# A change to a kernel

A Trainium2 kernel in raw Bass. Each change is traced through the code before it is run; then its result is given, and at the end why.

## The inputs

From the reference program:

~~~python
kernel_name = 'mk_cond_resid_d4_seqx_r4_29bfe0'
~~~

The reference program's inputs, by name, type and shape:

~~~text
x: float32 [64, 64, 256]
cond_1024: float32 [64, 256]
L0_cond_Wq: float32 [256, 256]
L0_cond_bq: float32 [256]
L0_cond_Wk_is: float32 [256, 256]
L0_cond_bk_is: float32 [256]
L0_cond_Wv_is: float32 [256, 256]
L0_cond_bv_is: float32 [256]
L0_cond_Wg: float32 [256, 1024]
L0_cond_bg: float32 [1024]
L0_cond_Wk_cs: float32 [256, 256]
L0_cond_bk_cs: float32 [256]
L0_cond_Wv_cs: float32 [256, 256]
L0_cond_bv_cs: float32 [256]
L0_cond_Wo_is: float32 [256, 256]
L0_cond_bo_is: float32 [256]
L0_cond_Wo_cs: float32 [256, 256]
L0_cond_bo_cs: float32 [256]
L0_cond_Wgate: float32 [512, 256]
L0_cond_bgate: float32 [256]
L0_cond_W1: float32 [256, 1024]
L0_cond_b1: float32 [1024]
L0_cond_W2: float32 [1024, 256]
L0_cond_b2: float32 [256]
L0_cond_ln1_g: float32 [256]
L0_cond_ln1_b: float32 [256]
L0_cond_ln2_g: float32 [256]
L0_cond_ln2_b: float32 [256]
L0_cond_Wout: float32 [256, 256]
L0_cond_bout: float32 [256]
L1_cond_Wx: float32 [256, 256]
L1_cond_Wh: float32 [256, 256]
L1_cond_b: float32 [256]
L2_cond_Wx: float32 [256, 1024]
L2_cond_Wh: float32 [256, 1024]
L2_cond_b: float32 [1024]
L3_cond_conv_b: float32 [256]
L3_cond_Wp: float32 [256, 128]
L3_cond_bp: float32 [128]
L3_cond_Ws: float32 [256, 64]
L3_cond_bs: float32 [64]
L3_cond_A_log: float32 [64]
L3_cond_dt_log: float32 [64]
L3_cond_Wo: float32 [64, 256]
L3_cond_bo: float32 [256]
~~~

## The kernel

This version passes the check below. Parts that the changes do not touch are left out, as marked.

~~~python
from contextlib import ExitStack
import concourse.bass as bass
from concourse import mybir
ALU = mybir.AluOpType
ACT = mybir.ActivationFunctionType
AX = mybir.AxisListType
F32 = mybir.dt.float32
BF16 = mybir.dt.bfloat16
P = 128
B, T, D = 64, 64, 256
H, DH, NK = 16, 16, 4
KT = D // P
HG = P // DH
CB = 8
CN = CB * T
NCH = B // CB
PAIRS = CB // 2
# ... lines 18 to 23 left out
def cond_resid_kernel(nc, a, out):
    ctx = ExitStack()
    with ctx:
        def sem(name):
            return ctx.enter_context(nc.semaphore(name))
        arena = ctx.enter_context(nc.sbuf_tensor("arena", [P, 52800], F32))
        psum = ctx.enter_context(nc.psum_tensor("psum", [P, 8, 512], F32))
        taken = [0]
        def carve(*dims):
            n = 1
            for d in dims:
                n *= d
            v = arena[:, taken[0]:taken[0] + n]
            taken[0] += n
            assert taken[0] <= 52800, taken[0]
            names = "abcd"[:len(dims)]
            if len(dims) == 1:
                return v
# ... lines 42 to 48 stand in the diff
        w_is = carve(KT, 2 * D)
        w_cs = carve(KT, 2 * D)
        w1 = carve(KT, FF)
# ... lines 52 to 59 left out
        kcsT = carve(KT, B, NK)
        kcs_bd = carve(KT, HG, CB * NK)
        vcs_rep = carve(PAIRS, D)
        vcs_bd = carve(PAIRS, D)
        v_bd = carve(CB, H // 2, 2, DH)
        e = carve(2 * 512)
        pT = carve(2 * PAIRS, P)
        contexts = carve(2 * KT, CN)
# ... lines 68 to 75 left out
        ffT = carve(KT, CN)
        hT = carve(FT, CN)
        xres = carve(KT, CN)
# ... lines 79 to 81 left out
        assert taken[0] <= overlay
        taken[0] = overlay
        zT, qT, kT = carve(KT, CN), carve(KT, CN), carve(KT, CN)
        k_bd = carve(KT, HG, CN)
# ... lines 86 to 91 left out
        condT = z_nat[:, 0, 0:KT * B].rearrange("p (k n) -> p k n", k=KT)
        gtT = z_nat[:, 1:3, :].rearrange("p a b -> p (a b)").rearrange("p (j k b) -> p j k b", j=NK, k=KT)
        vcs_nat = lnb[0:B]
        mask_f = x1_res[:, 1, 0:T]
        c_is, c_cs = cols[:, 32:34], cols[:, 34:36]
# ... lines 97 to 104 stand in the diff
        def col(name, k):
            c = COL[name] + k
            return cols[:, c:c + 1]
# ... lines 108 to 197 left out
        def count(value):
            return max(value, 0) if isinstance(value, int) else value
        def apart(eng):
            eng.sem_inc(passed, 1)
        def diag_rows(h):
            return slice(h * DH, (h + 1) * DH)
        kp = "(k p) n -> p k n"
        loads = []
        loads.append((wq, a["L0_cond_Wq"].rearrange(kp, p=P)))
        loads.append((wk, a["L0_cond_Wk_is"].rearrange(kp, p=P)))
        loads.append((wv, a["L0_cond_Wv_is"].rearrange(kp, p=P)))
        loads.append((zT, a["xT"].rearrange(kp, p=P)[:, :, 0:CN]))
        loads.append((cols[:, 0:NCOLS], a["cols0"]))
        first_loads, loads = loads, []
        loads.append((condT, a["condT"].rearrange(kp, p=P)))
        loads.append((wg, a["L0_cond_Wg"].rearrange(kp, p=P)))
        loads.append((bgc, a["bg_cols"]))
        loads.append((wvcs, a["L0_cond_Wv_cs"].rearrange(kp, p=P)))
        loads.append((wkcs, a["L0_cond_Wk_cs"].rearrange(kp, p=P)))
        loads.append((mask_f, a["mask"]))
        loads.append((hmask, a["hmask"]))
        loads.append((ident, a["ident"]))
        loads.append((vmask, a["vmask"]))
        cond_loads, loads = loads, []
        loads.append((w_is[:, :, 0:D], a["L0_cond_Wo_is"].rearrange(kp, p=P)))
        loads.append((w_cs[:, :, 0:D], a["L0_cond_Wo_cs"].rearrange(kp, p=P)))
        loads.append((wog_is, a["Wo_isT"].rearrange(kp, p=P)))
        loads.append((wog_cs, a["Wo_csT"].rearrange(kp, p=P)))
        loads.append((wgate, a["L0_cond_Wgate"].rearrange(kp, p=P)))
        gate_loads, loads = loads, []
        loads.append((w1, a["L0_cond_W1"].rearrange(kp, p=P)))
        loads.append((w2, a["L0_cond_W2"].rearrange(kp, p=P)))
        loads.append((wout, a["L0_cond_Wout"].rearrange(kp, p=P)))
        loads.append((ln1_g_row, a["L0_cond_ln1_g"].partition_broadcast(P)))
        loads.append((x1_b_row, a["L0_cond_ln1_b"].partition_broadcast(P)))
        loads.append((x1_res[:, 0, :], a["L0_cond_b2"].partition_broadcast(P)))
        loads.append((bias3[:, 2 * D:3 * D], a["L0_cond_bgate"].partition_broadcast(P)))
        LD_W = 16 * len(loads)
        LD_GATE = 16 * len(gate_loads)
# ... lines 237 to 255 stand in the diff
        cc, fc, ig, tc, h2n = carve(P), carve(P), carve(P), carve(P), carve(P)
        brow = carve(5 * D)
        bparts = carve(5 * D // 2).bitcast(BF16)
        bpart = carve(5 * D // 2).bitcast(BF16)
        ones = carve(B // 2).bitcast(BF16)
# ... lines 261 to 273 stand in the diff
        bpart_done = sem("bpart_done")
        brest_done = sem("brest_done")
# ... lines 276 to 288 left out
        tc_done = sem("tc_done")
        h2_done = sem("h2_done")
# ... lines 291 to 302 stand in the diff
        cvt_ps = sem("cvt_ps")
        cvt_done = sem("cvt_done")
# ... lines 305 to 311 left out
        v_done = sem("v_done")
        col3 = sem("col3")
# ... lines 314 to 330 stand in the diff
                step(t, t % 2)
            with eng.Fori(2, T // 2 - 1) as i:
# ... lines 333 to 338 left out
        def since(t, begin):
            return not isinstance(t, int) or t >= begin
        def sp_tail(sp):
            def load(landed, dst, src):
                sp.dma_start(dst, src).then_inc(landed, 16)
            sp.wait_ge(pv_ps, PAIRS * NCH)
            load(ld_bias, brow[:, 0:D], a["L1_cond_b"].partition_broadcast(P))
            load(ld_bias, brow[:, D:5 * D], a["L2_cond_b"].partition_broadcast(P))
            load(ld2, wx1, a["L1_cond_Wx"].rearrange(kp, p=P))
            load(ld2, wh1, a["L1_cond_Wh"].rearrange(kp, p=P))
            load(ld2, h1T, a["condT"].rearrange(kp, p=P))
            load(ld2, h2T, a["condT"].rearrange(kp, p=P))
            for k in range(KT):
# ... lines 352 to 394 stand in the diff
                return [psum[64 * h:64 * h + 64, bank, 0:n] for h in range(2)]
            def l1_x(t, r):
                pe.wait_ge(x1s_done, t + 1)
                pe.wait_ge(h1_done, count(t - 1))
                for h, o in enumerate(halves(r, P)):
                    mm(o, ones, bparts[:, h * P:(h + 1) * P], start=True, stop=False)
                for k in range(KT):
                    for h, o in enumerate(halves(r, P)):
                        mm(o, x1s[r][:, k, :], wx1[:, k, h * P:(h + 1) * P], start=False, stop=False)
            def l1_h(t, r):
                pe.wait_ge(h1t_done, t)
                for k in range(KT):
                    for h, o in enumerate(halves(r, P)):
                        x = mm(o, h1T[:, k, :], wh1[:, k, h * P:(h + 1) * P], start=False, stop=k == 1)
                x.then_inc(a1_ps, 1)
            def l2_part(r, k, src, w):
                for h in range(2):
                    x = mm(psum[64 * h:64 * h + 64, 2 + r, :], src[:, k, :], w[:, k, :, h * P:(h + 1) * P],
                           start=False, stop=w is wh2 and k == 1)
                return x
            def l2_bias(t, r):
                pe.wait_ge(x2_done, t + 1)
                pe.wait_ge(g_done, count(t - 1))
                bp = bparts[:, D:5 * D].rearrange("p (g n) -> p g n", g=4)
                for h in range(2):
                    mm(psum[64 * h:64 * h + 64, 2 + r, :], ones, bp[:, :, h * P:(h + 1) * P], start=True, stop=False)
# ... lines 421 to 424 left out
            def turn_h1(t):
# ... lines 426 to 428 left out
                pe.transpose(psum[:, 4, 0:P], h1n, ident).then_inc(h1t_ps, 1)
            def turn_h2(t):
                pe.wait_ge(h2_done, t + 1)
# ... lines 432 to 451 stand in the diff
                if before(t, T - 1):
                    turn_h1(t + 1)
                if before(t, T):
                    l2_part(r, 1, x2s[r], wx2)
                if since(t, 1):
# ... lines 457 to 462 stand in the diff
            l1_x(0, 0)
            l1_h(0, 0)
# ... lines 465 to 502 stand in the diff
                    n = 4 * j + g
                    h, i = g // 2, g % 2
                    pe.wait_ge(cvt_done, count(2 * (n - 1)))
                    for b in range(4):
                        q = h * 32 + j * CB + i * 4 + b
                        x = pe.transpose(psum[:, n % 2, b * P:(b + 1) * P], conv[:, :, q], ident)
# ... lines 509 to 511 left out
                if j > 1:
                    out_rows(4 * (j - 2) + 3)
# ... lines 514 to 520 stand in the diff
                            x = mm(psum[64 * h:64 * h + 64, 6 + w, :], wp[:, k, w * NS:(w + 1) * NS],
                                   cvT[h][:, k, :], start=k == 0, stop=k == 1)
# ... lines 523 to 525 left out
        def dve_tail(dve):
            tt = dve.tensor_tensor
            def cell(t):
# ... lines 529 to 531 left out
                tt(fc, ifo[:, 1, :], cc, ALU.mult).then_inc(fc_done, 1)
                dve.wait_ge(g_done, t + 1)
                tt(ig, ifo[:, 0, :], gg, ALU.mult).then_inc(ig_done, 1)
                dve.wait_ge(fc_done, t + 1)
                dve.wait_ge(ig_done, t + 1)
                tt(cc, fc, ig, ALU.add).then_inc(c_done, 1)
# ... lines 538 to 542 left out
            def layer1_out(t, r):
                dve.wait_ge(a2_ps, count(t - 1))
                dve.wait_ge(x3_done, count(t - 1))
                dve.wait_ge(x1s_done, t + 1)
                tt(x2s[r], h1T_ps, x1s[r], ALU.add).then_inc(x2_done, 1)
            def hidden(t, r):
                dve.wait_ge(tc_done, t + 1)
                dve.wait_ge(h2t_ps, t)
                tt(h2n, ifo[:, 2, :], tc, ALU.mult).then_inc(h2_done, 1)
                dve.wait_ge(h2t_ps, t + 1)
# ... lines 553 to 559 stand in the diff
            def step(t, r):
                if since(t, 1):
                    cell(t - 1)
                if before(t, T - 1):
                    copy_h1(t + 1)
                if since(t, 1):
# ... lines 566 to 575 stand in the diff
                                  ).then_inc(u_done, 1)
            dve.wait_ge(col3, 1)
            dve.scalar_tensor_tensor(out=cols3[:, 9:11], in0=cols3[:, 3:5], scalar=0.0, in1=cols3[:, 7:9],
                                     op0=ALU.max, op1=ALU.add).then_inc(col3, 1)
            dve.wait_ge(col3, 2)
            tt(cols3[:, 11:12], cols3[:, 9:10], cols3[:, 10:11], ALU.mult).then_inc(col3, 1)
            dve.wait_ge(col3, 3)
            dve.tensor_scalar(cols3[:, 12:13], cols3[:, 11:12], -1.0, 1.0, ALU.mult, ALU.add
                              ).then_inc(col3, 1)
            dve.wait_ge(u_ps, 4)
            dd = decay_data.rearrange("p (b t) -> p b t", t=T)
            dve.memset(dd, 1.0).then_inc(col3, 1)
            dve.wait_ge(col3, 5)
# ... lines 589 to 597 stand in the diff
                dve.wait_ge(ln_done, j + 1)
                dve.scalar_tensor_tensor(out=bt[:, r, :], in0=bt[:, r, :], scalar=0.0, in1=soft[:, r, :], op0=ALU.max,
                                         op1=ALU.add).then_inc(sp_done, 1)
            def drive(j):
                dve.wait_ge(sp_done, j + 1)
                dve.scalar_tensor_tensor(out=u[:, j, :], in0=u[:, j, :], scalar=cols3[:, 10:11], in1=bt[:, j % 2, :],
                                         op0=ALU.mult, op1=ALU.mult).then_inc(v_done, 1)
            def scan(j):
                dve.wait_ge(v_done, j + 1)
                dve.wait_ge(col3, 7)
                dve.wait_ge(yy_done, count(j - 1))
                dve.tensor_tensor_scan(st3[:, j % 2, :], decay_data, u[:, j, :], 0.0, ALU.mult, ALU.add
                                       ).then_inc(scan_done, 1)
            def read_out(j):
                dve.wait_ge(scan_done, j + 1)
# ... lines 613 to 663 stand in the diff
                a2 = psum[:, 2 + r, :].rearrange("p (g n) -> p g n", g=4)
                act.wait_ge(a2_ps, t + 1)
                act.wait_ge(h2_done, t)
                ac(ifo, a2[:, 0:3], ACT.Sigmoid).then_inc(ifo_done, 1)
                ac(gg, a2[:, 3], ACT.Tanh).then_inc(g_done, 1)
            def layer1(t, r):
                act.wait_ge(a1_ps, t + 1)
                act.wait_ge(h1t_ps, t)
                ac(h1n, psum[:, r, 0:P], ACT.Tanh).then_inc(h1_done, 1)
# ... lines 673 to 683 stand in the diff
                if before(t, T - 1):
# ... lines 685 to 707 stand in the diff
                act.wait_ge(sp_done, count(j - 1))
                log_part(soft[:, r, :], bt[:, r, :], j + 1).then_inc(ln_done, 1)
# ... lines 710 to 726 stand in the diff
                stage(t, t % 2)
            keep(0, 0)
            with pool.Fori(2, T // 2) as i:
                stage(2 * i, 0)
                keep(2 * i - 3, 1)
                stage(2 * i + 1, 1)
# ... lines 733 to 743 stand in the diff
            step(0, None, 1)
            step(1, 0, 2)
            with eng.Fori(2, NCH - 1) as c:
# ... lines 747 to 750 left out
        def _(sp):
            def load(landed, dst, src):
                sp.dma_start(dst, src).then_inc(landed, 16)
            def load_zt(n):
                sp.wait_ge(v_ps, 2 * n)
                apart(sp)
                load(ld_zt, zT, a["xT"].rearrange(kp, p=P)[:, :, bass.ds(n * CN, CN)])
            def load_vcs(c):
                apart(sp)
                src = vcs_dram.rearrange("j (i s) n -> s j i n", s=2)[:, :, bass.ds(c * PAIRS, PAIRS), :]
                for half in range(2):
                    for j in range(NK):
                        sp.dma_start(vcs_rep[64 * half + j:64 * half + 64:NK],
                                     src[half, j].unsqueeze(0).broadcast_to([H, PAIRS, D])).then_inc(ld_vcs, 16)
            def spread_k(c):
                sp.wait_ge(zero_done, 1)
                apart(sp)
                sp.wait_ge(kt_done, KT * (c + 1))
                apart(sp)
                sp.wait_ge(scores_ps, PAIRS * c)
                for h in range(HG):
                    sp.dma_start(k_bd[diag_rows(h), :, h, :], kT[diag_rows(h)]).then_inc(ld_kbd, 16)
            for dst, dram in first_loads:
                load(ld_first, dst, dram)
            for dst, dram in cond_loads:
                load(ld_cond, dst, dram)
            spread_k(0)
            for dst, dram in gate_loads:
                load(ld_gate, dst, dram)
            sp.wait_ge(vcs_done, NK)
            sp.dma_start(vcs_dram.rearrange("j b n -> b j n"), vcs_nat).then_inc(st_vcs, 16)
            sp.wait_ge(st_vcs, 16)
            load_vcs(0)
            load_zt(1)
            for dst, dram in loads:
                load(ld_w, dst, dram)
            def step(c, q, n):
                if n is not None and since(n, 2):
                    load_zt(n)
                if q is not None:
                    sp.wait_ge(iz_done, PAIRS * q)
                    apart(sp)
                    load(ld_zn, z_nat, a["x_nat"].rearrange("(c i p) n -> c p i n", i=PAIRS, p=P)[q])
                    sp.wait_ge(xout_done, KT * q)
                    apart(sp)
                    load(ld_xr, xres, a["xT"].rearrange(kp, p=P)[:, :, bass.ds(q * CN, CN)])
                if n is not None:
                    sp.wait_ge(vcsbd_done, n)
# ... lines 799 to 803 left out
        def _(pe):
            mm = pe.matmul
# ... lines 806 to 839 left out
            def bias_rows():
# ... lines 841 to 843 left out
                for i, c_ in enumerate((c_is, c_cs)):
                    for k in range(KT):
                        x = mm(psum[:, 7, i * D + k * P:i * D + (k + 1) * P], c_[:, k:k + 1].broadcast_to([P, P]),
                               ident, start=True, stop=True)
# ... lines 848 to 903 left out
            def transposes(c, p):
# ... lines 905 to 910 left out
                pe.transpose(cspT_ps, cs_e.rearrange("p a b -> p (a b)"), ident).then_inc(pt_ps, 1)
# ... lines 912 to 929 left out
            def project(q, i, nq):
# ... lines 931 to 937 left out
                if i >= 2:
                    pe.wait_ge(abias_done, count(PAIRS * q + i - 1))
                bank = 4 + 2 * (i % 2)
# ... lines 941 to 957 left out
            def ff_up(q, i):
# ... lines 959 to 963 left out
                if i >= 4:
                    pe.wait_ge(gelu_done, count(FT * q + i - 3))
# ... lines 966 to 1059 left out
        def layer_norm(dve, q, ks):
# ... lines 1061 to 1066 left out
            dve.tensor_scalar(ve, mv[:, :, 1], EPS, None, ALU.add).then_inc(ves, 1)
# ... lines 1068 to 1072 left out
        def _(dve):
            tt, ts = dve.tensor_tensor, dve.tensor_scalar
            def setup():
                dve.wait_ge(ld_cond, LD_COND)
                dve.tensor_copy(mask_l[:], ident[:, 0:T]).then_inc(mask_done, 1)
                dve.tensor_copy(mask_r[:], mask_f).then_inc(mask_done, 1)
                dve.wait_ge(gt_ps, 1)
                tt(gtT.rearrange("p j k b -> p (j k) b"), psum[:, 6, :].rearrange("p (a b) -> p a b", b=B),
                   bgc.unsqueeze(2).broadcast_to([P, NK * KT, B]), ALU.add).then_inc(gt_done, 1)
# ... lines 1082 to 1086 left out
                for g in range(KT):
                    ts(kcsT[:, g].rearrange("p b j -> p j b"),
                       psum[:, 7, g * 256:(g + 1) * 256].rearrange("p (j b) -> p j b", b=B),
                       col("bk_cs", g), None, ALU.add).then_inc(kcs_done, 1)
            def gate_weights():
# ... lines 1092 to 1096 left out
                tt(c_is, psum[:, 6, 0:2], cols[:, COL["bo_is"]:COL["bo_is"] + 2], ALU.add).then_inc(cst_done, 1)
                tt(c_cs, psum[:, 6, 2:4], cols[:, COL["bo_cs"]:COL["bo_cs"] + 2], ALU.add).then_inc(cst_done, 1)
            def bias_rows():
                dve.wait_ge(ld_w, LD_W)
                tt(x1_b_row, x1_b_row, x1_res[:, 0, :], ALU.add).then_inc(half_done, 1)
# ... lines 1102 to 1106 left out
            def qkv(n):
                dve.wait_ge(scores_ps, PAIRS * n)
                for g in range(KT):
                    dve.wait_ge(kq_ps, 4 * n + 3 + g)
                    ts(qT[:, g, :], psum[:, 6 + g, :], col("bq", g), None, ALU.add).then_inc(qt_done, 1)
# ... lines 1112 to 1124 left out
            def shift(c, p):
                u = PAIRS * c + p + 1
                dve.wait_ge(nmax_done, u)
                dve.wait_ge(pt_ps, count(u - 1))
                tt(e3, s3, nmax.unsqueeze(2).broadcast_to([P, H, T]), ALU.subtract).then_inc(sub_done, 1)
                dve.wait_ge(csmax_done, u)
                tt(cs_e, cs3, csm.unsqueeze(2).broadcast_to([P, H, NK]), ALU.subtract).then_inc(cssub_done, 1)
            def sums(c, p):
                u = PAIRS * c + p + 1
                dve.wait_ge(exp_done, u)
                dve.tensor_reduce(rsum, e3, AX.X, ALU.add).then_inc(rsum_done, 1)
                dve.wait_ge(csexp_done, u)
                dve.tensor_reduce(css, cs_e, AX.X, ALU.add).then_inc(cssum_done, 1)
# ... lines 1138 to 1140 left out
                tt(e3, e3, rinv.unsqueeze(2).broadcast_to([P, H, T]), ALU.mult).then_inc(p_done, 1)
# ... lines 1142 to 1144 left out
                tt(cs_e, cs_e, css.unsqueeze(2).broadcast_to([P, H, NK]), ALU.mult).then_inc(csp_done, 1)
# ... lines 1146 to 1149 left out
            def add_bias(q, i):
                dve.wait_ge(a_ps, PAIRS * q + i + 1)
                dve.wait_ge(f_done, count(PAIRS * q + i - 1))
                banks = psum[:, 4 + 2 * (i % 2):6 + 2 * (i % 2), :].rearrange("p a n -> p (a n)")
                tt(proj3[:, i % 2], banks[:, 0:3 * D], bias3, ALU.add).then_inc(abias_done, 1)
            def fuse(q, i):
# ... lines 1156 to 1159 left out
                dve.scalar_tensor_tensor(out=x3[:, 1], in0=x3[:, 2], scalar=1.0, in1=x3[:, 1], op0=ALU.add,
# ... lines 1161 to 1165 left out
                dve.scalar_tensor_tensor(out=lnb[:, i, :], in0=x3[:, 1], scalar=0.5, in1=x3[:, 0], op0=ALU.mult,
                                         op1=ALU.add).then_inc(f_done, 1)
            def copy_xT(q, turned, bank, dst, g, b, copied):
                for k in range(KT):
                    dve.wait_ge(turned, KT * q + k + 1)
                    ts(dst[:, k, :], psum[:, bank + k, :], col(g, k), col(b, k), ALU.mult, ALU.add
                       ).then_inc(copied, 1)
            def add_ff(q, i):
# ... lines 1174 to 1177 left out
                tt(lnb[:, i, :], psum[:, 4 + i, 0:D], x1_res[:, i, :], ALU.add).then_inc(y_done, 1)
            def residual(q):
                dve.wait_ge(ld_xr, 16 * (q + 1))
# ... lines 1181 to 1187 stand in the diff
            def split_biases():
                dve.wait_ge(ld_bias, 32)
                dve.wait_ge(bones, 3)
                for i in range(3):
                    row = slice(32 * i, 32 * i + 1)
                    dve.wait_ge(brest_done, i)
                    dve.tensor_copy(bparts[row], brow[row]).then_inc(bpart_done, 1)
                    if i < 2:
                        dve.tensor_copy(bpart, brow).then_inc(bpart_done, 1)
                        dve.wait_ge(bpart_done, 2 * i + 2)
                        tt(brow, brow, bpart, ALU.subtract).then_inc(brest_done, 1)
            def step(c, q, n):
                for p in range(PAIRS):
# ... lines 1201 to 1209 left out
                    if p == 1 and q is not None and since(q, 1):
# ... lines 1211 to 1267 left out
        def _(act):
            ac = act.activation
            def keys(n):
                act.wait_ge(ld_kbd, 16 * HG * n)
                for g in range(KT):
                    act.wait_ge(kq_ps, 4 * n + g + 1)
                    ac(kT[:, g, :], psum[:, 4 + g, :], ACT.Identity, bias=col("bk_is", g)).then_inc(kt_done, 1)
            def values(n):
                act.wait_ge(pv_ps, PAIRS * n)
                act.wait_ge(v_ps, 2 * n + 1)
                for half in range(2):
                    for h2 in range(2):
                        dst, src = values_of(0, half, h2)
                        ac(dst, src, ACT.Copy).then_inc(v0_done, 1)
            def exps(c, p):
                u = PAIRS * c + p + 1
                act.wait_ge(sub_done, u)
                ac(e, e, ACT.Exp, scale=SCALE).then_inc(exp_done, 1)
                act.wait_ge(cssub_done, u)
                ac(cs_e, cs_e, ACT.Exp, scale=SCALE).then_inc(csexp_done, 1)
            def copies(c, p):
                u = PAIRS * c + p + 1
                act.wait_ge(pt_ps, u)
                act.wait_ge(pv_ps, count(u - 1))
                ac(pT[:, 4:8, :], pT_ps[:, 4:8, :], ACT.Copy).then_inc(pt1_done, 1)
                if p == 0 and isinstance(c, int) and c == 0:
                    act.wait_ge(zero_done, 2)
                for half in range(2):
                    d = slice(half * 64, half * 64 + 64)
                    ac(cs_pT[d, d], cspT_ps[:, d], ACT.Copy).then_inc(cspt_done, 1)
            def copy_contexts(c, p):
# ... lines 1299 to 1301 left out
                ac(contexts[:, :, p * P:(p + 1) * P], contexts_ps, ACT.Copy).then_inc(ctx_done, 1)
            def gate(q, i):
                act.wait_ge(abias_done, PAIRS * q + i + 1)
                g = proj3[:, i % 2, 2 * D:3 * D]
                ac(g, g, ACT.Tanh, scale=0.5).then_inc(th_done, 1)
# ... lines 1307 to 1353 left out
        def _(pool):
            tt = pool.tensor_tensor
# ... lines 1356 to 1379 left out
            def mix(q, i):
# ... lines 1381 to 1383 left out
                tt(x3[:, 1], x3[:, 1], x3[:, 0], ALU.subtract).then_inc(dd_done, 1)
# ... lines 1385 to 1387 left out
                tt(x3[:, 0], x3[:, 0], z_nat[:, i, :], ALU.add).then_inc(iz_done, 1)
            def tail(q, p):
                if p == 0:
# ... lines 1391 to 1393 left out
                    tt(rstd, ve, neg_half, ALU.pow).then_inc(rstd1, 1)
# ... lines 1395 to 1404 left out
                if p == 3:
                    pool.wait_ge(ve2, q + 1)
                    tt(rstd, ve, neg_half, ALU.pow).then_inc(rstd2, 1)
# ... lines 1408 to 1454 left out
~~~

## The check

Each version is built for the chip and then run in the instruction-level simulator with its race detector on. The run must end, and the outputs must be finite and agree with the reference within bounds. A version can fail by a data race, a semaphore race, a deadlock, NaN or inf, wrong values, a read of memory that it has not written, or a refusal by the build. The simulator fills memory that was never written with NaN and refuses most reads of bytes that still belong to an earlier tile.

## Change 1, to the kernel above

~~~diff
--- before.py
+++ after.py
@@ -42,7 +42,7 @@
             return v.rearrange(f"p ({' '.join(names)}) -> p {' '.join(names)}",
                                **{n: d for n, d in zip(names, dims)})
         ident = carve(P)
-        xT_all = carve(KT, T, B)
+        xT_all = carve(KT, B, T)
         phase_start = taken[0]
         overlay = phase_start + (T + B) * D
         wq, wk, wv = carve(KT, D), carve(KT, D), carve(KT, D)
@@ -97,8 +97,7 @@
         mask_l = ctx.enter_context(nc.sbuf_tensor("mask_l", [P, T], BF16))
         mask_r = ctx.enter_context(nc.sbuf_tensor("mask_r", [P, T], BF16))
         vcs_dram = nc.dram_tensor("vcs_dram", (NK, B, D), F32, kind="Internal").ap()
-        x3_dram = nc.dram_tensor("x3_dram", (T, B, D), F32, kind="Internal").ap()
-        x3r_dram = nc.dram_tensor("x3r_dram", (T, B, D), F32, kind="Internal").ap()
+        taps_dram = nc.dram_tensor("taps_dram", (D, P), F32, kind="Internal").ap()
         COL = {name: 2 * i for i, name in enumerate(COLS0)}
         NCOLS = 2 * (len(COLS0) - 1) + FT
         bgc = proj3[:, 0, 0:8]
@@ -237,19 +236,23 @@
         LD_FIRST = 16 * len(first_loads)
         LD_COND = 16 * len(cond_loads)
         taken[0] = phase_start
-        toeplitz = carve(T, D)
-        x3r = carve(B, D)
-        assert taken[0] == overlay
+        toeplitz = carve(P, T)
+        x3r = carve(P, B)
+        cp_rows, cp_cols = carve(D), carve(KT, P)
+        decay_data = carve(CN)
+        cvT = carve(KT, CN), carve(KT, CN)
+        bt, ct, soft, st3, y3 = (carve(2, CN) for _ in range(5))
+        out_rows_sb = carve(16, 2, D)
+        assert taken[0] <= overlay
+        taken[0] = overlay
         ws, wp, wo3 = carve(KT, NS), carve(KT, 2 * NS), carve(D)
-        cols3 = carve(16)
+        cols3 = carve(18)
         buffers = taken[0]
         wx1, wh1 = carve(KT, D), carve(KT, D)
         wx2, wh2 = carve(KT, 4, D), carve(KT, 4, D)
         x1s = [carve(KT, B), carve(KT, B)]
         x2s = [carve(KT, B), carve(KT, B)]
-        x3pair = carve(KT, 2, B)
-        x3s = [x3pair[:, :, r, :] for r in range(2)]
-        x3n = carve(D)
+        x3s = [carve(KT, B), carve(KT, B)]
         h1T, h2T = carve(KT, B), carve(KT, B)
         h1n = carve(P)
         ifo, gg = carve(3, P), carve(P)
@@ -261,13 +264,6 @@
         taken[0] = buffers
         conv = carve(P, B)
         u = carve(4, CN)
-        taken[0] = P
-        decay_data = carve(CN)
-        cvT = carve(KT, CN), carve(KT, CN)
-        bt, ct, soft, st3, y3 = (carve(2, CN) for _ in range(5))
-        taken[0] = phase_start + T * D
-        x3t = carve(B // 2, D)
-        bo_row = carve(D)
         ld2 = sem("ld2")
         ld_toe = sem("ld_toe")
         bones = sem("bones")
@@ -291,12 +287,12 @@
         h2t_ps = sem("h2t_ps")
         h2t_done = sem("h2t_done")
         x3_done = sem("x3_done")
-        x3_ps = sem("x3_ps")
-        x3n_done = sem("x3n_done")
+        ld_cp = sem("ld_cp")
+        cp_ps = sem("cp_ps")
+        cp_done = sem("cp_done")
+        st_cp = sem("st_cp")
         x3all_done = sem("x3all_done")
         ld3 = sem("ld3")
-        ld_x3r = sem("ld_x3r")
-        ld_x3t = sem("ld_x3t")
         u_ps = sem("u_ps")
         u_done = sem("u_done")
         conv_ps = sem("conv_ps")
@@ -314,17 +310,13 @@
         scan_done = sem("scan_done")
         yy_done = sem("yy_done")
         yo_ps = sem("yo_ps")
-        xb_done = sem("xb_done")
-        o_done = sem("o_done")
+        bo_done = sem("bo_done")
+        o_done = [sem(f"o_done_{r}") for r in range(2)]
         st_out = sem("st_out")
-        st_x3 = sem("st_x3")
         st_x3r = sem("st_x3r")
         conv_done = [sem(f"conv_done_{r}") for r in range(2)]
         LD2 = 16 * 8
-        LATE = 3 * T // 4
-        def tiles(g):
-            j, h = g // 2, g % 2
-            return slice(16 * h + 4 * j, 16 * h + 4 * j + 4)
+        LD3 = 16 * 11
         STEPS = T
         def wave(eng, step):
             for t in range(4):
@@ -352,43 +344,37 @@
                 load(ld2, wx2[:, k], a["L2_cond_Wx"].rearrange("(k p) (g n) -> k p g n", p=P, n=D)[k])
                 load(ld2, wh2[:, k], a["L2_cond_Wh"].rearrange("(k p) (g n) -> k p g n", p=P, n=D)[k])
             load(ld3, ws, a["L3_cond_Ws"].rearrange(kp, p=P))
-            load(ld3, wp, a["L3_cond_Wp"].rearrange(kp, p=P))
+            for r in range(2):
+                load(ld3, wp[64 * r:64 * r + 64],
+                     a["L3_cond_Wp"].rearrange("(r c p) n -> r p c n", r=2, p=64)[r])
             for h in range(2):
                 load(ld3, wo3[64 * h:64 * h + 64], a["L3_cond_Wo"])
-            load(ld3, cols3[:, 0:7], a["cols3"])
+            load(ld3, cols3[:, 0:5], a["cols3"][:, 0:5])
+            for r in range(2):
+                for c in range(2):
+                    sp.dma_start(cols3[64 * r:64 * r + 64, 5 + c:6 + c], a["cols3"][64 * c:64 * c + 64, 5 + r:6 + r],
+                                 allow_slow_non_contiguous=True).then_inc(ld3, 16)
+            sp.dma_start(cols3[:, 13:15], a["L3_cond_bo"].rearrange("(k p) -> p k", p=P),
+                         allow_slow_non_contiguous=True).then_inc(ld3, 16)
             sp.wait_ge(xout_done, KT * NCH)
-            cp = a["cond_pad"]
-            load(ld_toe, toeplitz[0:T].rearrange("p t d -> p (t d)"),
-                 bass.AP(cp.tensor, D, [[D, T], [1, T * D]]))
-            def store(t):
-                sp.wait_ge(x3n_done, t + 1)
-                apart(sp)
-                sp.dma_start(x3_dram[bass.ds(t - 1, 2)].rearrange("o b n -> (o b) n"), x3n).then_inc(st_x3, 16)
-                for r in range(2):
-                    sp.dma_start(x3r_dram[bass.ds(T - t - r, 1)].rearrange("o b n -> (o b) n"),
-                                 x3n[B * r:B * (r + 1)]).then_inc(st_x3r, 16)
-            store(1)
-            with sp.Fori(1, LATE // 2) as i:
-                store(2 * i + 1)
-            sp.wait_ge(st_x3r, 16 * LATE)
-            load(ld_x3r, x3r[T - LATE:T], x3r_dram[T - LATE:T])
-            with sp.Fori(LATE // 2, T // 2) as i:
-                store(2 * i + 1)
-            sp.wait_ge(st_x3, 8 * T)
-            sp.wait_ge(st_x3r, 16 * T)
-            load(ld_x3r, x3r[0:T - LATE], x3r_dram[0:T - LATE])
-            sp.wait_ge(conv_ps, 16)
-            x3_tiles = x3_dram.rearrange("t (i s) n -> s t i n", s=2)
-            load(ld_x3t, bo_row, a["L3_cond_bo"].partition_broadcast(P))
-            for g in range(8):
-                for h in range(2):
-                    load(ld_x3t, x3t[T * h:T * h + T, 4 * g:4 * g + 4, :], x3_tiles[h][:, tiles(g), :])
-            out_tiles = out.rearrange("(i h) t n -> (h t) i n", h=2)
-            for g in range(8):
-                sp.wait_ge(o_done, 2 * (g + 1))
-                sp.dma_start(out_tiles[:, tiles(g), :], x3t[:, 4 * g:4 * g + 4, :]
-                             ).then_inc(st_out, 16)
-            sp.wait_ge(st_out, 16 * 8)
+            load(ld_cp, cp_rows, a["cond_pad"])
+            sp.wait_ge(cp_done, 1)
+            sp.dma_start(taps_dram.rearrange("(k p) j -> p k j", p=P), cp_cols).then_inc(st_cp, 16)
+            sp.wait_ge(st_cp, 16)
+            for r in range(2):
+                load(ld_toe, toeplitz[64 * r:64 * r + 64],
+                     bass.AP(taps_dram.tensor, r * P * P + 1, [[1, T], [P, P], [1, T]]))
+            for t in range(T):
+                sp.wait_ge(x3_done, t + 1)
+                for k in range(KT):
+                    row = 64 * k + T - 1 - t
+                    sp.dma_start(x3r[row:row + 1], x3s[t % 2][:, k, :]).then_inc(st_x3r, 16)
+            out_tiles = out.rearrange("b t n -> (b t) n").rearrange("(m q p) n -> m p q n", q=2, p=P)
+            for m in range(16):
+                j, h, i = m // 4, m // 2 % 2, m % 2
+                sp.wait_ge(o_done[m % 2], m // 2 + 1)
+                sp.dma_start(out_tiles[8 * h + 2 * j + i], out_rows_sb[:, m]).then_inc(st_out, 16)
+            sp.wait_ge(st_out, 16 * 16)
         def pe_tail(pe):
             mm = pe.matmul
             def halves(bank, n):
@@ -432,20 +418,11 @@
                 pe.wait_ge(h2t_done, t)
                 pe.wait_ge(x3_done, t)
                 pe.transpose(psum[:, 5, 0:P], h2n, ident).then_inc(h2t_ps, 1)
-            def turn_x3(t):
-                pe.wait_ge(x3_done, t + 1)
-                pe.wait_ge(x3n_done, t - 1)
-                apart(pe)
-                for k in range(KT):
-                    x = pe.transpose(psum[:, 6, k * P:(k + 1) * P], x3pair[:, k].rearrange("p r b -> p (r b)"), ident)
-                x.then_inc(x3_ps, 2)
             def step(t, r):
                 if since(t, 1):
                     l2_h(t - 1, 1 - r)
                 if before(t, T - 1):
                     l1_h(t + 1, 1 - r)
-                if since(t, 2) and r == 1:
-                    turn_x3(t - 2)
                 if before(t, T):
                     l2_bias(t, r)
                     l2_part(r, 0, x2s[r], wx2)
@@ -457,6 +434,10 @@
                     turn_h2(t - 1)
                 if before(t, T - 2):
                     l1_x(t + 2, r)
+            pe.wait_ge(ld_cp, 16)
+            for k in range(KT):
+                x = pe.transpose(psum[:, 6, k * P:(k + 1) * P], cp_rows[:, k * P:(k + 1) * P], ident)
+            x.then_inc(cp_ps, 1)
             pe.wait_ge(ld2, LD2)
             pe.wait_ge(bones, 3)
             pe.wait_ge(bpart_done, 5)
@@ -465,38 +446,48 @@
             l1_x(1, 1)
             turn_h1(0)
             wave(pe, step)
-            turn_x3(T - 1)
-            pe.wait_ge(ld3, 16 * 5)
+            pe.wait_ge(ld3, LD3)
             pe.wait_ge(x3all_done, T)
             for j in range(4):
                 pe.wait_ge(u_done, count(j - 1))
                 for k in range(KT):
                     for h in range(2):
-                        rhs = xT_all[:, k, :, h * 32 + j * CB:h * 32 + (j + 1) * CB].rearrange("p t b -> p b t")
+                        rhs = xT_all[:, k, h * 32 + j * CB:h * 32 + (j + 1) * CB, :]
                         x = mm(psum[64 * h:64 * h + 64, j % 2, :], ws[:, k, :], rhs, start=k == 0, stop=k == 1)
                 x.then_inc(u_ps, 1)
-            pe.wait_ge(ld_toe, 16)
-            pe.wait_ge(ld_x3r, 32)
-            for i in range(P // 8):
-                pe.wait_ge(conv_done[i % 2], count((i - 4) // 2 + 1))
+            pe.wait_ge(ld_toe, 32)
+            pe.wait_ge(st_x3r, 32 * T)
+            for i in range(8):
+                for r in range(2):
+                    pe.wait_ge(conv_done[r], count(i - 1))
                 for j in range(8):
-                    for h in range(2):
-                        d = h * P + 8 * i + j
-                        x = mm(psum[64 * h:64 * h + 64, 2 + i % 4, j * B:(j + 1) * B], toeplitz[0:T, :, d],
-                               x3r[0:T, :, d], start=True, stop=True)
+                    for r in range(2):
+                        for c in range(2):
+                            d = 64 * c + 8 * i + j
+                            x = mm(psum[64 * c:64 * c + 64, 2 + 2 * (i % 2) + r, j * B:(j + 1) * B],
+                                   toeplitz[64 * r:64 * r + 64, d, :], x3r[64 * r:64 * r + 64, d, :],
+                                   start=True, stop=True)
                 x.then_inc(conv_ps, 1)
             pe.wait_ge(u_done, 4)
             pe.wait_ge(conv_done[0], 8)
             pe.wait_ge(conv_done[1], 8)
+            pe.wait_ge(bo_done, KT)
             def out_rows(m):
                 j, h, i = m // 4, m // 2 % 2, m % 2
+                bank = 2 + m % 4
+                pe.wait_ge(o_done[m % 2], count(m // 2 - 1))
+                for q in range(2):
+                    b0 = h * 32 + j * CB + 4 * i + 2 * q
+                    for k in range(KT):
+                        mm(psum[:, bank, q * D + k * P:q * D + (k + 1) * P],
+                           xT_all[:, k, b0:b0 + 2, :].rearrange("p b t -> p (b t)"), ident,
+                           start=q + k == 0, stop=False, is_transpose=True, skip_group_check=True)
                 pe.wait_ge(yy_done, j + 1)
-                pe.wait_ge(o_done, count(m - 3))
                 for q in range(2):
                     t = 2 * i + q
-                    x = mm(psum[:, 2 + m % 4, q * D:(q + 1) * D],
+                    x = mm(psum[:, bank, q * D:(q + 1) * D],
                            y3[64 * h:64 * h + 64, j % 2, t * P:(t + 1) * P], wo3[64 * h:64 * h + 64, :],
-                           start=True, stop=True)
+                           start=False, stop=q == 1, skip_group_check=True)
                 x.then_inc(yo_ps, 1)
             for j in range(4):
                 for g in range(4):
@@ -514,7 +505,6 @@
                 pe.wait_ge(cvt_done, 8 * (j + 1))
                 pe.wait_ge(b_done, j)
                 pe.wait_ge(ct_done, j)
-                pe.wait_ge(x3n_done, T)
                 for w in range(2):
                     for k in range(KT):
                         for h in range(2):
@@ -553,7 +543,7 @@
                 hT_ps = psum[:, 5, 0:P].rearrange("p (k b) -> p k b", k=KT)
                 dve.wait_ge(h2t_done, t)
                 dve.tensor_copy(h2T, hT_ps).then_inc(h2t_done, 1)
-                dve.wait_ge(x3_ps, t - r)
+                dve.wait_ge(st_x3r, count(32 * (t - 1)))
                 dve.wait_ge(x3all_done, count(t - 1))
                 dve.wait_ge(x2_done, t + 1)
                 tt(x3s[r], hT_ps, x2s[r], ALU.add).then_inc(x3_done, 1)
@@ -566,10 +556,12 @@
                     hidden(t - 1, 1 - r)
                 if before(t, T - 1):
                     layer1_out(t + 1, 1 - r)
+            dve.wait_ge(cp_ps, 1)
+            dve.tensor_copy(cp_cols, psum[:, 6, 0:D].rearrange("p (k j) -> p k j", k=KT)).then_inc(cp_done, 1)
             copy_h1(0)
             layer1_out(0, 0)
             wave(dve, step)
-            dve.wait_ge(ld3, 16 * 5)
+            dve.wait_ge(ld3, LD3)
             for j in range(4):
                 dve.wait_ge(u_ps, j + 1)
                 dve.tensor_scalar(u[:, j, :], psum[:, j % 2, :], cols3[:, 0:1], None, ALU.add
@@ -589,9 +581,10 @@
             dve.memset(dd[:, :, 0:1], 0.0).then_inc(col3, 1)
             dve.wait_ge(col3, 6)
             dve.tensor_scalar(dd, dd, cols3[:, 12:13], None, ALU.mult).then_inc(col3, 1)
-            for i in range(0, P // 8, 2):
+            for i in range(8):
                 dve.wait_ge(conv_ps, i + 1)
-                dve.tensor_copy(conv[:, 8 * i:8 * i + 8, :], psum[:, 2 + i % 4, :].rearrange("p (d b) -> p d b", b=B)
+                dve.tensor_copy(conv[:, 8 * i:8 * i + 8, :],
+                                psum[:, 2 + 2 * (i % 2), :].rearrange("p (d b) -> p d b", b=B)
                                 ).then_inc(conv_done[0], 1)
             def softplus(j):
                 r = j % 2
@@ -613,51 +606,46 @@
                 dve.wait_ge(ct_done, j + 1)
                 dve.wait_ge(yo_ps, count(4 * (j - 1)))
                 tt(y3[:, j % 2, :], st3[:, j % 2, :], ct[:, j % 2, :], ALU.mult).then_inc(yy_done, 1)
-            def out_add(m):
-                dve.wait_ge(xb_done, m // 4 + 1)
+            def out_copy(m):
                 dve.wait_ge(yo_ps, m + 1)
-                rows = x3t[:, 2 * m:2 * m + 2, :].rearrange("p a n -> p (a n)")
-                tt(rows, psum[:, 2 + m % 4, :], rows, ALU.add).then_inc(o_done, 1)
+                dve.tensor_copy(out_rows_sb[:, m].rearrange("p q n -> p (q n)"), psum[:, 2 + m % 4, :]
+                                ).then_inc(o_done[0], 1)
             def copy_conv(j, g):
                 n = 4 * j + g
                 conv_t = psum[:, n % 2, :].rearrange("p (b k t) -> p b k t", k=KT, t=T)
                 dve.wait_ge(cvt_ps, n + 1)
                 dve.wait_ge(bc_ps, j)
-                for k in range(KT):
-                    dve.tensor_scalar(
-                        cvT[g // 2][:, k, g % 2 * 256:(g % 2 + 1) * 256].rearrange("p (b t) -> p b t", t=T),
-                        conv_t[:, :, k, :], cols3[:, 5 + k:6 + k], None, ALU.add).then_inc(cvt_done, 1)
+                dve.tensor_scalar(
+                    cvT[g // 2][:, 0, g % 2 * 256:(g % 2 + 1) * 256].rearrange("p (b t) -> p b t", t=T),
+                    conv_t[:, :, 0, :], cols3[:, 5:6], None, ALU.add).then_inc(cvt_done, 1)
+                dve.tensor_scalar(
+                    cvT[g // 2][:, 1, g % 2 * 256:(g % 2 + 1) * 256].rearrange("p (b t) -> p b t", t=T),
+                    conv_t[:, :, 1, :], cols3[:, 6:7], None, ALU.add).then_inc(cvt_done, 1)
             for j in range(4):
                 copy_conv(j, 0)
                 copy_conv(j, 1)
-                if j > 1:
-                    out_add(4 * (j - 2))
                 copy_conv(j, 2)
                 if j > 1:
-                    out_add(4 * (j - 2) + 1)
+                    out_copy(4 * (j - 2))
                 copy_conv(j, 3)
                 if j:
                     softplus(j - 1)
                     drive(j - 1)
-                if j > 1:
-                    out_add(4 * (j - 2) + 2)
-                if j:
                     scan(j - 1)
                     read_out(j - 1)
                 if j > 1:
-                    out_add(4 * (j - 2) + 3)
+                    out_copy(4 * (j - 2) + 2)
                 dve.wait_ge(bc_ps, j + 1)
                 dve.wait_ge(v_done, count(j - 1))
                 dve.tensor_scalar(bt[:, j % 2, :], psum[:, 6, :], cols3[:, 1:2], None, ALU.add
                                   ).then_inc(b_done, 1)
-            for m in (8, 9, 10):
-                out_add(m)
+            out_copy(8)
             softplus(3)
             drive(3)
             scan(3)
             read_out(3)
-            for m in range(11, 16):
-                out_add(m)
+            for m in (10, 12, 14):
+                out_copy(m)
         def act_tail(act):
             ac = act.activation
             def gates(t, r):
@@ -673,11 +661,6 @@
             def cell_tanh(t):
                 act.wait_ge(c_done, t + 1)
                 ac(tc, cc, ACT.Tanh).then_inc(tc_done, 1)
-            def rows(t):
-                act.wait_ge(x3_ps, t + 1)
-                act.wait_ge(st_x3, 8 * (t - 1))
-                act.wait_ge(st_x3r, 16 * (t - 1))
-                ac(x3n, psum[:, 6, 0:D], ACT.Copy).then_inc(x3n_done, 2)
             def step(t, r):
                 if since(t, 1):
                     gates(t - 1, 1 - r)
@@ -685,23 +668,30 @@
                     layer1(t + 1, 1 - r)
                 if since(t, 1):
                     cell_tanh(t - 1)
-                if since(t, 2) and r == 1:
-                    rows(t - 2)
             layer1(0, 0)
             wave(act, step)
-            rows(T - 1)
             def log_part(dst, src, n0):
                 ac(dst, src, ACT.Abs).then_inc(abs_done, 1)
                 act.wait_ge(abs_done, n0 + 1)
                 ac(dst, dst, ACT.Exp, scale=-1.0).then_inc(ex_done, 1)
                 act.wait_ge(ex_done, n0 + 1)
                 return ac(dst, dst, ACT.Ln, bias=1.0)
-            act.wait_ge(ld3, 16 * 5)
+            act.wait_ge(ld3, LD3)
             log_part(cols3[:, 7:9], cols3[:, 3:5], 0).then_inc(col3, 1)
-            for i in range(1, P // 8, 2):
+            act.wait_ge(u_ps, 4)
+            for i in range(8):
+                if i == 1:
+                    for k in range(KT):
+                        x = xT_all[:, k].rearrange("p b t -> p (b t)")
+                        ac(x, x, ACT.Identity, bias=cols3[:, 13 + k:14 + k]).then_inc(bo_done, 1)
                 act.wait_ge(conv_ps, i + 1)
-                ac(conv[:, 8 * i:8 * i + 8, :], psum[:, 2 + i % 4, :].rearrange("p (d b) -> p d b", b=B), ACT.Copy
+                ac(conv[:, 64 + 8 * i:64 + 8 * i + 8, :],
+                   psum[:, 3 + 2 * (i % 2), :].rearrange("p (d b) -> p d b", b=B), ACT.Copy
                    ).then_inc(conv_done[1], 1)
+            def out_copy(m):
+                act.wait_ge(yo_ps, m + 1)
+                ac(out_rows_sb[:, m].rearrange("p q n -> p (q n)"), psum[:, 2 + m % 4, :], ACT.Copy
+                   ).then_inc(o_done[1], 1)
             for j in range(4):
                 r = j % 2
                 act.wait_ge(b_done, j + 1)
@@ -710,17 +700,22 @@
                 act.wait_ge(bc_ps, j + 1)
                 act.wait_ge(yy_done, count(j - 1))
                 ac(ct[:, r, :], psum[:, 7, :], ACT.Tanh, bias=cols3[:, 2:3]).then_inc(ct_done, 1)
+                if j:
+                    out_copy(4 * (j - 1) + 1)
+                    out_copy(4 * (j - 1) + 3)
+            out_copy(13)
+            out_copy(15)
         def pool_tail(pool):
             def stage(t, r):
                 pool.wait_ge(x2_done, count(t - 1))
                 pool.wait_ge(a1_ps, count(t - 1))
                 apart(pool)
-                pool.tensor_copy(x1s[r], xT_all[:, :, bass.ds(t, 1), :].rearrange("p k o b -> p k (o b)")
+                pool.tensor_copy(x1s[r], xT_all[:, :, :, bass.ds(t, 1)].rearrange("p k b o -> p k (b o)")
                                  ).then_inc(x1s_done, 1)
             def keep(t, r):
                 pool.wait_ge(x3_done, t + 1)
                 apart(pool)
-                pool.tensor_copy(xT_all[:, :, bass.ds(t, 1), :].rearrange("p k o b -> p k (o b)"), x3s[r]
+                pool.tensor_copy(xT_all[:, :, :, bass.ds(t, 1)].rearrange("p k b o -> p k (b o)"), x3s[r]
                                  ).then_inc(x3all_done, 1)
             pool.wait_ge(xout_done, KT * NCH)
             for t in range(4):
@@ -733,11 +728,6 @@
                 keep(2 * i - 2, 0)
             for t in range(T - 3, T):
                 keep(t, t % 2)
-            for q in range(4):
-                pool.wait_ge(ld_x3t, 16 * 17)
-                pool.tensor_tensor(x3t[:, 8 * q:8 * q + 8, :], x3t[:, 8 * q:8 * q + 8, :],
-                                   bo_row.unsqueeze(1).broadcast_to([P, 8, D]), ALU.add
-                                   ).then_inc(xb_done, 1)
         block = ctx.enter_context(nc.Block())
         def pipeline(eng, first, step):
             first()
@@ -1181,7 +1171,7 @@
                 for m in range(KT):
                     dve.wait_ge(wout_ps, KT * q + m + 1)
                     dve.scalar_tensor_tensor(
-                        out=xT_all[:, m, :, bass.ds(q * CB, CB)].rearrange("p t b -> p b t"),
+                        out=xT_all[:, m, bass.ds(q * CB, CB), :],
                         in0=psum[:, 6 + m, :].rearrange("p (b t) -> p b t", t=T), scalar=col("bout", m),
                         in1=xres[:, m, :].rearrange("p (b t) -> p b t", t=T), op0=ALU.add,
                         op1=ALU.add).then_inc(xout_done, 1)
~~~

### Trace

1. Hunks in order.
   - `xT_all` becomes (KT, B, T). `taps_dram` replaces the two x3 DRAM buffers.
   - Below `overlay`: `toeplitz`, `x3r`, `cp_rows`, `cp_cols`, `decay_data`, `cvT`, five pairs, `out_rows_sb`. `cols3` grows to 18 and `x3s` becomes two buffers.
   - Semaphores: `ld_cp`, `cp_ps`, `cp_done`, `st_cp`, `bo_done` are new; `o_done` becomes a pair; `LD3` is 176.
   - SP: split `wp` and `cols3` loads, tap transpose through DRAM, per-step stores of `x3s` into `x3r`, 16 output stores.
   - PE: `turn_x3` goes; tap transposes enter bank 6; conv runs over row halves; `out_rows` transposes `xT_all` into banks 2 to 5.
   - DVE: `hidden` waits on `st_x3r`; even output copies.
   - ACT: `rows` goes; bias added into `xT_all`; half of conv; odd copies.
   - Pool: new strides, `xb_done` loop removed. L0 writes `xT_all` in the new order.

2. Space. Words from `phase_start`: 8192 + 8192 + 256 + 256 + 512 + 2048 + 5120 + 8192 = 32768. `overlay` is 128 * 256 = 32768 words further, so `assert taken[0] <= overlay` holds exactly. Above it, `x3n` (256) goes and `cols3` gains 2.

3. Do the early writes below `overlay` hit live layer-0 data? SP passes `sp.wait_ge(xout_done, KT * NCH)` before `cp_rows`, and the last layer-0 result comes from that increment. The later stores and the DVE tail writes follow it. `ident` and `xT_all` lie before `phase_start`.

4. Tap path. `cp_rows` loads, PE waits `ld_cp` 16 and transposes into bank 6, DVE waits `cp_ps` and copies, SP waits `cp_done`, stores, and waits `st_cp` 16. The Toeplitz read has index (128r + d)*128 + 1 + s + t, whose last column is 1 + 63 + 63 = 127, in bounds. Bank 6 had its last layer-0 read before `xout_done` completed.

5. Load counts. `ld3`: ws 1, wp 2, wo3 2, cols3 1, four column pieces, bo 1 = 11, as in `LD3`. `ld_toe` is 2 DMAs against 32. Both are waited at their full total.

6. Conv values. `x3r` row 64r + 63 - t holds channels 128r + d. For r, c, i, j the output goes to partition half c, conv slot 64r + 8i + j, channel 128r + 64c + 8i + j. After transposition the partition is 64r + 8i + j and k is c. The `wp` load "(r c p)" and the `cols3` pieces `[64 * c:..., 5 + r]` give the same mapping. Row halves write different banks, 2 + 2*(i%2) + r, so the row-tile collision that the Trainium skill's PSUM page describes does not arise here. At i = 2 PE waits for 1 in both `conv_done`; at i = 7 for 6.

7. `out_rows`. The first transpose has `start=True`, clearing the bank's bits; the other three find clear bits and overwrite; the y3 matmuls with `start=False` then add. The PSUM page says fp32 transposes set the bits. `bo_done` reaches 2 before any of this, and ACT adds the bias only after `u_ps` 4, when PE has finished reading `xT_all` for u.

8. Output semaphores and deadlock. PE waits `o_done[m % 2]` for m//2 - 1: m = 4 needs 1 (m = 0), m = 11 needs 4 (1, 3, 5, 7), m = 14 needs 6 (0 to 10). ACT at j = 1 stops on `yo_ps` 2 after `ln_done` and `ct_done` have been incremented, so DVE can still run `softplus(1)` and `read_out(1)`, and PE can produce m = 0 to 3 at j = 2. At the end, DVE copies m = 8 before `softplus(3)`. The exact PE lines that place most of these calls are left out; the printed dependencies show no cycle. Each `o_done` element has one incrementing engine.

9. Output shape: `out_tiles[8h + 2j + i]` with q covers batch pair 32h + 8j + 4i + 2q, equal to `b0`. The order of values is right.

10. Now the `x3s` reuse. DVE writes `x3s[r]` at step t after `dve.wait_ge(st_x3r, count(32 * (t - 1)))`. SP per t does `sp.wait_ge(x3_done, t + 1)` and issues two DMAs, each adding 16 to `st_x3r`. Totals fit: DMAs of steps 0 to t-2 contribute 32(t-1). Question: can other increments fill that count?

11. At t = 2 the wait is 32. DVE has already incremented `x3_done` to 2 at step 1, so SP, which never waits for `st_x3r`, may have issued all four DMAs of t = 0 and t = 1. The four can raise the semaphore to 64. Sixteen from t = 0, k = 0 plus sixteen from t = 1, k = 0 meet 32 while t = 0, k = 1 is still reading `x3s[0]`. DVE then overwrites `x3s[0]`.

12. Does queue order close it? The DMA page says completion is not FIFO per issuing engine and that two DMAs in flight on one semaphore can fill each other's count. Do other DVE waits close it? `x3all_done` is Pool's copy; `x2_done` belongs to layer 1; `h2t_ps` is PE's. None follows an SP store. A middle step, t = 33, waits for 1024 with up to 1088 possible; at t = 63 the wait is 1984 against 2048. The same gap is present each time.

13. Contrast: the removed `store` waited for `x3n_done`, and ACT's `rows` waited for the full count of every store issued so far, so only one batch was in flight. PE's `pe.wait_ge(st_x3r, 32 * T)` is at the full total and is sound.

14. Remaining points. `x3r[row:row+1]` is [1, 128, 64] against a [128, 64] source; element counts agree, and the printed lines do not show the builder's shape rule. Pool's "p k b o -> p k (b o)" merges a size-one dim, which is expressible by stride 64.

15. Weighing: values, space and progress close. The open fault is the shared `st_x3r` wait in `hidden`, which stores from step t-1 can help meet in place of step t-2's. It is first reachable at t = 2. A detector that considers possible increments would report it as a semaphore race; in practice the older DMA usually finishes well before, so numbers would likely stay right. The forecast is a semaphore race, with a pass possible if the detector treats one queue's increments as ordered.

Verdict before the run: it fails with a semaphore race (chance of passing: 36 in 100).

### Result

The version failed with a semaphore race.

~~~text
SemaphoreRace: DVE (I-4060) waits for semaphore $232 st_x3r >= 32, which can be met by SP (I-302) (incremented it to 16), SP (I-303) (incremented it to 32) and also by SP (I-305) (incremented it to 48), SP (I-306) (incremented it to 64): on hardware the wait may pass after either.
~~~

## Trying a fix

Steps 10 and 11 found this: DVE's wait for `st_x3r` >= 32 in `hidden` at t = 2 counts SP I-302 and I-303, but I-305 and I-306 can fill it. Each `x3s` buffer needs its own store semaphore, so that only its own completed stores count.

~~~diff
--- before.py
+++ after.py
@@ -314,5 +314,5 @@
         o_done = [sem(f"o_done_{r}") for r in range(2)]
         st_out = sem("st_out")
-        st_x3r = sem("st_x3r")
+        st_x3r = [sem(f"st_x3r_{r}") for r in range(2)]
         conv_done = [sem(f"conv_done_{r}") for r in range(2)]
         LD2 = 16 * 8
@@ -369,5 +369,5 @@
                 for k in range(KT):
                     row = 64 * k + T - 1 - t
-                    sp.dma_start(x3r[row:row + 1], x3s[t % 2][:, k, :]).then_inc(st_x3r, 16)
+                    sp.dma_start(x3r[row:row + 1], x3s[t % 2][:, k, :]).then_inc(st_x3r[t % 2], 16)
             out_tiles = out.rearrange("b t n -> (b t) n").rearrange("(m q p) n -> m p q n", q=2, p=P)
             for m in range(16):
@@ -457,5 +457,6 @@
                 x.then_inc(u_ps, 1)
             pe.wait_ge(ld_toe, 32)
-            pe.wait_ge(st_x3r, 32 * T)
+            for r in range(2):
+                pe.wait_ge(st_x3r[r], 16 * T)
             for i in range(8):
                 for r in range(2):
@@ -544,5 +545,5 @@
                 dve.wait_ge(h2t_done, t)
                 dve.tensor_copy(h2T, hT_ps).then_inc(h2t_done, 1)
-                dve.wait_ge(st_x3r, count(32 * (t - 1)))
+                dve.wait_ge(st_x3r[r], 16 * (t - r))
                 dve.wait_ge(x3all_done, count(t - 1))
                 dve.wait_ge(x2_done, t + 1)
~~~

At step t the same-parity stores already issued total 16 * (t - r), and the next ones on that semaphore follow the `x3_done` increment of the write behind this wait. PE waits for 16 * T on each, the full totals. The count stays linear in the loop variable. One more semaphore is used, which likely fits after number 232. A fault hidden behind the first message, in the convolution or output code, is the larger remaining risk. Chance of passing: 82 in 100.

The patched version passed the check.

The pass confirms the split of `st_x3r`, in simulation only; the patched version was not run on a chip. The four edits were tested together, as they belong together. The patch cures the fault: one step's stores can still be in flight while the other buffer is written, so it gives up no overlap, only one more semaphore, which the build accepted. The forecast's hidden second fault did not appear. No other printed wait shows the same slip.

## Why change 1 failed

The deciding rule is on the Trainium skill's DMA page: DMAs in flight on one semaphore can fill each other's count, and completion is not FIFO per issuing engine. Before the change, `rows` rewrote the one buffer `x3n` only after `st_x3` and `st_x3r` had reached the full count of the stores issued so far. On a chip, `x3s[0]` could be overwritten during its store; the corruption itself was not run.

The trace in hindsight. Steps 10 to 12 decided it, with the right buffer, semaphore and first trip. Step 12 has two false numbers. "with up to 1088 possible": before DVE's write at t = 33, stores 0 to 32 give 33 * 32 = 1056. "1984 against 2048": stores 0 to 62 give 63 * 32 = 2016. The gap is 32 each time. Step 11's split of the count does not hold when the stores are spread over the same engines: in one ring a later store's write comes after an earlier store's read, so all sixteen increments from t = 1, k = 0 would mean that t = 0, k = 1 had been read. What can happen is that engines that are ahead raise the semaphore for all four stores and make up 32, while an engine that is behind still reads `x3s[0]` for t = 0. The result settles step 15's doubt: the detector does not take increments from one SP queue as ordered. That the numbers "would likely stay right" was a guess, not run. Step 8 rested partly on left-out PE lines; the patched version keeps those waits and ends. It also settles step 14's shape doubt, since it builds with that store.

To carry over. When DMAs on several buffers raise one semaphore, find for each reuse wait which of them can be in flight. A count below the total of those issued can be filled by newer ones, unless their increments are ordered after the wait or after the increments that it counts.
